# A change to a kernel

A Trainium2 kernel in Tile for eight cores. Each change is traced through the code before it is run; then its result is given, and at the end why.

## The inputs

From the reference program:

~~~python
kernel_name = 'mk_flamingo_gated_d2_seqx_r8_3b3645'
~~~

The reference program's inputs, by name, type and shape, before any split over the cores:

~~~text
x: bfloat16 [16, 100, 128]
ctx_1024: bfloat16 [16, 1444, 128]
g_xattn: bfloat16 [2]
g_ffn: bfloat16 [2]
L0_xattn_ln_m_w: bfloat16 [128]
L0_xattn_ln_m_b: bfloat16 [128]
L0_xattn_ln_l_w: bfloat16 [128]
L0_xattn_ln_l_b: bfloat16 [128]
L0_xattn_Wq: bfloat16 [128, 512]
L0_xattn_Wkv: bfloat16 [128, 1024]
L0_xattn_Wout: bfloat16 [512, 128]
L0_ffn_weight: bfloat16 [128, 128]
L0_ffn_aux_weight1: bfloat16 [128, 128]
L0_ffn_aux_weight2: bfloat16 [128, 128]
L0_ffn_bias: bfloat16 [128]
L1_xattn_Wq: bfloat16 [1024, 128]
L1_xattn_Wk: bfloat16 [1024, 128]
L1_xattn_Wv: bfloat16 [1024, 128]
L1_xattn_Wo: bfloat16 [128, 1024]
L1_xattn_bo: bfloat16 [128]
L1_ffn_W_in: bfloat16 [128, 128]
L1_ffn_in_norm_w: bfloat16 [128]
L1_ffn_Wr: bfloat16 [8, 128]
L1_ffn_expert_bias: bfloat16 [8]
L1_ffn_Wg: bfloat16 [8, 512, 128]
L1_ffn_Wu: bfloat16 [8, 512, 128]
L1_ffn_Wd: bfloat16 [8, 128, 512]
L1_ffn_enorm_w: bfloat16 [8, 128]
L1_ffn_out_norm_w: bfloat16 [128]
L1_ffn_W_out: bfloat16 [128, 128]
~~~

## The kernel

This version passes the check below.

~~~python
from concourse import mybir
F32 = mybir.dt.float32
BF = mybir.dt.bfloat16
AF = mybir.ActivationFunctionType
ALU = mybir.AluOpType
AX = mybir.AxisListType
NB = 2
NT = 100
D = 128
NK = 1444
MAIN = 1408
TAIL = NK - MAIN
NE = 8
FF = 512
EPS = 1e-5
REPS = 1.1920928955078125e-07
CORES = ("core_a", "core_b", "hbm")
def input_shard_spec():
    return {"x": (CORES, None, None), "ctx_1024": (CORES, None, None)}
def kernel(tc, ins, outs):
    nc = tc.nc
    with (
        tc.sbuf_pool(name="const", bufs=1) as cp,
        tc.sbuf_pool(name="work", bufs=2) as wk,
        tc.sbuf_pool(name="probs", bufs=6) as pp,
        tc.psum_pool(name="ps_s", bufs=2) as ps_s,
        tc.psum_pool(name="ps_o", bufs=2) as ps_o,
        tc.psum_pool(name="ps_m", bufs=2) as ps_m,
        nc.allow_low_precision(reason="bf16 matmul operands"),
    ):
        Kernel(tc, ins, outs[0], cp, wk, pp, ps_s, ps_o, ps_m).run()
class Fillers:
    def __init__(self):
        self.q = []
    def add(self, *gens):
        self.q.extend(gens)
    def advance(self, n):
        while n > 0 and self.q:
            try:
                next(self.q[0])
                n -= 1
            except StopIteration:
                self.q.pop(0)
    def drain(self):
        self.advance(10**9)
class Kernel:
    def __init__(self, tc, ins, out, cp, wk, pp, ps_s, ps_o, ps_m):
        self.tc, self.nc, self.ins, self.out = tc, tc.nc, ins, out
        self.cp, self.wk, self.pp = cp, wk, pp
        self.ps_s, self.ps_o, self.ps_m = ps_s, ps_o, ps_m
        self.fill = Fillers()
    def m(self, shape, name, dtype=F32):
        return self.ps_m.tile(shape, dtype, tag="m", name=name)
    def s2(self, name):
        return self.ps_s.tile([128, 2, 512], F32, tag="s", name=name)
    def raw_col(self, name, eng):
        raw = self.cp.tile([128, 1], BF, name=name + "_raw")
        eng.dma_start(out=raw[:], in_=self.ins[name].rearrange("(d o) -> d o", o=1))
        return raw
    def row(self, name, n, eng):
        t = self.cp.tile([128, n], BF, name=name + "_r")
        src = self.ins[name]
        src = src[:, :].flatten() if len(src.shape) > 1 else src[:]
        eng.dma_start(out=t[:], in_=src.partition_broadcast(128))
        return t
    def cvt(self, r, name):
        t = self.cp.tile([128, 1], F32, name=name)
        self.nc.vector.tensor_copy(out=t[:], in_=r[:])
        return t
    def load_ctx(self, b, eng, a, c):
        ctx = self.ins["ctx_1024"]
        if a < 11:
            eng.dma_start(
                out=self.ctx[b][:, a:c, :], in_=ctx[b, 0:MAIN, :].rearrange("(p j) d -> p j d", j=11)[:, a:c, :]
            )
        else:
            eng.dma_start(out=self.ctx[b][0:TAIL, 11, :], in_=ctx[b, MAIN:NK, :])
    def load_w1(self, n, eng):
        t = self.cp.tile([128, 8, D], BF, name="w1" + n)
        eng.dma_start(out=t[:], in_=self.ins["L1_xattn_" + n].rearrange("(k p) d -> p k d", p=128))
        self.w1[n] = t
    def startup(self):
        from concourse.masks import make_identity
        nc, cp, ins = self.nc, self.cp, self.ins
        sp, act, dve = nc.sync, nc.scalar, nc.vector
        names = {"wl": "L0_xattn_ln_l_w", "bl": "L0_xattn_ln_l_b", "wm": "L0_xattn_ln_m_w", "bm": "L0_xattn_ln_m_b"}
        self.idf = cp.tile([128, 128], F32, name="idf")
        make_identity(nc, self.idf[:])
        self.mhalf = cp.tile([128, 16], F32, name="mhalf")
        dve.memset(self.mhalf[:], -0.5)
        self.ctx = [cp.tile([128, 12, D], BF, name=f"ctx{b}") for b in range(NB)]
        self.ctxT = [cp.tile([128, 12, D], BF, name=f"ctxT{b}") for b in range(NB)]
        for b in range(NB):
            dve.memset(self.ctx[b][:, 11, :], 0.0)
        self.qTm = cp.tile([128, NB, 2, 4, NT], BF, name="qTm")
        for i in range(2):
            nc.gpsimd.memset(self.qTm[64 - 64 * i : 128 - 64 * i, :, i, :, :], 0.0)
        self.x100 = cp.tile([NT, NB, D], BF, name="x100")
        sp.dma_start(out=self.x100[:], in_=ins["x"].rearrange("b t d -> t b d"))
        self.load_ctx(0, act, 0, 4)
        self.wkv0 = cp.tile([128, 1024], BF, name="wkv0")
        sp.dma_start(out=self.wkv0[:], in_=ins["L0_xattn_Wkv"][:, :])
        raw = {"wm": self.raw_col(names["wm"], act)}
        self.wq0 = cp.tile([128, 512], BF, name="wq0")
        sp.dma_start(out=self.wq0[:], in_=ins["L0_xattn_Wq"][:, :])
        raw["wl"] = self.raw_col(names["wl"], act)
        raw["bl"] = self.raw_col(names["bl"], sp)
        self.load_ctx(0, act, 4, 11)
        self.load_ctx(0, sp, 11, 12)
        self.wm_r = self.row(names["wm"], D, sp)
        self.bm_r = self.row(names["bm"], D, sp)
        raw["bm"] = self.raw_col(names["bm"], sp)
        self.wl_r = self.row(names["wl"], D, sp)
        self.bl_r = self.row(names["bl"], D, sp)
        self.load_ctx(1, sp, 0, 11)
        self.load_ctx(1, sp, 11, 12)
        self.w1 = {}
        self.load_w1("Wq", sp)
        self.load_w1("Wk", sp)
        self.gx = self.row("g_xattn", 2, sp)
        self.gf = self.row("g_ffn", 2, sp)
        self.mvl = cp.tile([NT, NB, 2], F32, name="mv_lat")
        self.r2 = cp.tile([NT, NB], F32, name="r2")
        self.z = cp.tile([NT, NB, D], BF, name="zlat")
        self.lq = cp.tile([128, NB, NT], BF, name="lq")
        self.lk = cp.tile([128, NB, NT], BF, name="lk")
        self.kT = cp.tile([128, NB, 4, NT], BF, name="kT")
        self.qw = cp.tile([128, NB, 8, NT], BF, name="qw")
        self.lat = cp.tile([NT, NB, D], BF, name="lat")
        self.lat_stats(0)
        self.idb = cp.tile([128, 128], BF, name="idb")
        dve.tensor_copy(out=self.idb[:], in_=self.idf[:])
        self.ctx_stats(0, 0)
        self.ctx_transpose(0, 0, act.copy)
        self.wm_c = self.cvt(raw["wm"], "wm_c")
        wc = cp.tile([128, 128], BF, name="wc")
        dve.tensor_scalar(out=wc[:], in0=self.idf[:], scalar1=-1.0 / 128, scalar2=self.wm_c[:], op0=ALU.add, op1=ALU.mult)
        self.wkT = cp.tile([128, 4, D], BF, name="wkT")
        t = self.m([128, 4, D], "wkT_ps")
        for k in range(4):
            nc.tensor.matmul(t[:, k, :], lhsT=self.wkv0[:, k * 128 : (k + 1) * 128], rhs=wc[:], start=True, stop=True)
        act.copy(out=self.wkT[:], in_=t[:])
        self.lat_z(0)
        self.wl_c = self.cvt(raw["wl"], "wl_c")
        self.bl_c = self.cvt(raw["bl"], "bl_c")
        for _ in self.lat_q(0):
            pass
        self.ctx_values(0, 0, dve)
        self.ctx_transpose(0, 4, act.copy)
        self.ctx_stats(0, 4)
        self.bm_c = self.cvt(raw["bm"], "bm_c")
        self.bd = cp.tile([128, 1], F32, name="bd")
        dve.tensor_tensor(out=self.bd[:], in0=self.bl_c[:], in1=self.bm_c[:], op=ALU.subtract)
    def late_loads(self):
        nc, cp, ins = self.nc, self.cp, self.ins
        sp = nc.sync
        self.wout0 = cp.tile([128, 4, D], BF, name="wout0")
        sp.dma_start(out=self.wout0[:], in_=ins["L0_xattn_Wout"].rearrange("(k p) d -> p k d", p=128))
        self.f0 = []
        for i, n in enumerate(("L0_ffn_weight", "L0_ffn_aux_weight1", "L0_ffn_aux_weight2")):
            t = cp.tile([128, D], BF, name=f"f0_{i}")
            sp.dma_start(out=t[:], in_=ins[n][:, :])
            self.f0.append(t)
        self.fb0 = cp.tile([128, D], BF, name="fb0")
        nc.gpsimd.memset(self.fb0[:], 0.0)
        sp.dma_start(out=self.fb0[0:1, :], in_=ins["L0_ffn_bias"].rearrange("(o d) -> o d", o=1))
        bo_raw = self.raw_col("L1_xattn_bo", sp)
        self.load_w1("Wv", sp)
        self.woT1 = cp.tile([128, 8, D], BF, name="woT1")
        sp.dma_start_transpose(out=self.woT1[:], in_=ins["L1_xattn_Wo"][:, :])
        inw_raw = self.raw_col("L1_ffn_in_norm_w", sp)
        onw_raw = self.raw_col("L1_ffn_out_norm_w", sp)
        self.win = cp.tile([128, D], BF, name="win")
        sp.dma_start(out=self.win[:], in_=ins["L1_ffn_W_in"][:, :])
        self.wr = cp.tile([128, D], BF, name="wr")
        nc.gpsimd.memset(self.wr[:], 0.0)
        sp.dma_start(out=self.wr[0:NE, :], in_=ins["L1_ffn_Wr"][:, :])
        self.eb_r = self.row("L1_ffn_expert_bias", NE, sp)
        self.enw_r = self.row("L1_ffn_enorm_w", NE * D, sp)
        self.woutT = cp.tile([128, 1, D], BF, name="woutT")
        sp.dma_start_transpose(out=self.woutT[:], in_=ins["L1_ffn_W_out"][:, :])
        self.wgT = cp.tile([128, 1, NE * FF], BF, name="wgT")
        sp.dma_start_transpose(out=self.wgT[:], in_=ins["L1_ffn_Wg"].rearrange("e f d -> (e f) d"))
        self.wuT = cp.tile([128, 1, NE * FF], BF, name="wuT")
        sp.dma_start_transpose(out=self.wuT[:], in_=ins["L1_ffn_Wu"].rearrange("e f d -> (e f) d"))
        self.wdT = cp.tile([128, 4, NE * D], BF, name="wdT")
        sp.dma_start_transpose(out=self.wdT[:], in_=ins["L1_ffn_Wd"].rearrange("e d f -> (e d) f"))
        self.late_raw = dict(bo=bo_raw, inw=inw_raw, onw=onw_raw)
    def late_consts(self):
        nc, cp = self.nc, self.cp
        self.ones = cp.tile([128, 128], BF, name="ones")
        nc.gpsimd.memset(self.ones[:], 1.0)
        self.sel = cp.tile([128, 256], BF, name="sel")
        nc.gpsimd.memset(self.sel[:], 0.0)
        nc.gpsimd.memset(self.sel[:, 127:128], 1.0)
        self.erow = cp.tile([128, 16, 128], BF, name="erow")
        nc.gpsimd.tensor_copy(out=self.erow[:], in_=self.idf[:, 0:16].unsqueeze(2).to_broadcast([128, 16, 128]))
        self.rd = [cp.tile([128, NT], BF, name=f"rd{i}") for i in range(2)]
        self.nrd = 0
        for t in self.rd:
            nc.gpsimd.memset(t[:], 0.0)
        self.tgx = cp.tile([128, 2], F32, name="tgx")
        nc.scalar.activation(out=self.tgx[:], in_=self.gx[:], func=AF.Tanh)
        self.tgf = cp.tile([128, 2], F32, name="tgf")
        nc.scalar.activation(out=self.tgf[:], in_=self.gf[:], func=AF.Tanh)
    def moe_bufs(self):
        cp = self.cp
        self.oT1, self.x3T, self.hTb, self.hTf, self.actb, self.ow, self.sq = ([] for _ in range(7))
        for b in range(NB):
            for lst, name, shape, dt in (
                (self.oT1, "oT1", [128, 16, NT], BF), (self.x3T, "x3T", [128, NT], F32),
                (self.hTb, "hTb", [128, NT], BF), (self.hTf, "hTf", [128, NT], F32),
                (self.actb, "actb", [128, NE, 4, NT], BF), (self.ow, "ow", [128, NT], BF),
                (self.sq, "sq", [128, NT], BF),
            ):
                lst.append(cp.tile(shape, dt, name=f"{name}_{b}"))
    def rsqrt(self, dst, src, eps, scale=None):
        nc = self.nc
        p, n = src.shape[0], src.shape[1]
        if scale is None:
            nc.vector.tensor_scalar(out=dst, in0=src, scalar1=eps, scalar2=None, op0=ALU.add)
        else:
            nc.vector.tensor_scalar(out=dst, in0=src, scalar1=scale, scalar2=eps, op0=ALU.mult, op1=ALU.add)
        self.pow(dst)
    def pow(self, t):
        p, n = t.shape[0], t.shape[1]
        self.nc.gpsimd.tensor_tensor(out=t, in0=t, in1=self.mhalf[0:p, 0:n], op=ALU.pow)
    def stats(self, x, mv, tag):
        nc, wk = self.nc, self.wk
        st = wk.tile([128, 6], F32, name="st_" + tag, tag="st")
        p = x.shape[0]
        nc.vector.bn_stats(out=st[0:p, :], in_=x)
        nc.vector.bn_aggr(out=mv, in_=st[0:p, :])
    def norm_T(self, x, name):
        nc, wk = self.nc, self.wk
        mv = wk.tile([NT, 2], F32, name="mv_" + name, tag="mv")
        rs = wk.tile([NT, 1], F32, name="rs_" + name, tag="rs")
        self.stats(x, mv[:], name)
        self.rsqrt(rs[:], mv[:, 1:2], EPS)
        yield
        xn = wk.tile([NT, D], BF, name="xn", tag="xn")
        nc.vector.tensor_scalar(out=xn[:], in0=x, scalar1=mv[:, 0:1], scalar2=rs[:], op0=ALU.subtract, op1=ALU.mult)
        yield
        t = self.m([128, NT], "xT_ps", BF)
        nc.tensor.transpose(t[:], xn[:], self.idb[0:NT, 0:NT])
        xT = wk.tile([128, NT], BF, name="xT", tag="xT")
        nc.vector.tensor_copy(out=xT[:], in_=t[:])
        yield
        self.nT = xT
    def lat_stats(self, b):
        self.stats(self.x100[:, b, :], self.mvl[:, b, :], f"lat{b}")
        self.rsqrt(self.r2[:, b : b + 1], self.mvl[:, b, 1:2], EPS * EPS, scale=1.0 + EPS)
    def lat_z(self, b):
        self.nc.vector.tensor_scalar(
            out=self.z[:, b, :], in0=self.x100[:, b, :], scalar1=self.mvl[:, b, 0:1], scalar2=self.r2[:, b : b + 1],
            op0=ALU.subtract, op1=ALU.mult,
        )
    def lat_q(self, b):
        nc = self.nc
        zT = self.m([128, NT], "zT", BF)
        nc.tensor.transpose(zT[:], self.z[:, b, :], self.idb[0:NT, 0:NT])
        self.zT = zT
        nc.vector.tensor_scalar(
            out=self.lq[:, b, :], in0=zT[:], scalar1=self.wl_c[:], scalar2=self.bl_c[:], op0=ALU.mult, op1=ALU.add
        )
        yield
        t = self.m([128, 4, NT], "qT_ps")
        for k in range(4):
            nc.tensor.matmul(t[:, k, :], lhsT=self.wq0[:, k * 128 : (k + 1) * 128], rhs=self.lq[:, b, :], start=True, stop=True)
        nc.scalar.mul(out=self.qTm[0:64, b, 0, :, :], in_=t[0:64, :, :], mul=0.125)
        nc.vector.tensor_scalar(out=self.qTm[64:128, b, 1, :, :], in0=t[64:128, :, :], scalar1=0.125, scalar2=None, op0=ALU.mult)
        yield
        for i in range(2):
            t = self.m([128, 4, NT], "qw_ps")
            for k in range(4):
                nc.tensor.matmul(t[:, k, :], lhsT=self.wkT[:, k, :], rhs=self.qTm[:, b, i, k, :], start=True, stop=True)
            eng = (nc.scalar.copy, nc.vector.tensor_copy)[i]
            eng(out=self.qw[:, b, 4 * i : 4 * i + 4, :], in_=t[:])
            yield
    def lat_kv(self, b):
        nc = self.nc
        zT = self.m([128, NT], "zT", BF)
        nc.tensor.transpose(zT[:], self.z[:, b, :], self.idb[0:NT, 0:NT])
        nc.vector.tensor_scalar(
            out=self.lk[:, b, :], in0=zT[:], scalar1=self.wl_c[:], scalar2=self.bd[:], op0=ALU.mult, op1=ALU.add
        )
        yield
        t = self.m([128, 4, NT], "kT_ps")
        for k in range(4):
            nc.tensor.matmul(t[:, k, :], lhsT=self.wkv0[:, k * 128 : (k + 1) * 128], rhs=self.lk[:, b, :], start=True, stop=True)
        nc.vector.tensor_copy(out=self.kT[:, b, :, :], in_=t[:])
        yield
        nc.vector.tensor_tensor(out=self.lat[:, b, :], in0=self.z[:, b, :], in1=self.wl_r[0:NT, :], op=ALU.mult)
        nc.vector.tensor_tensor(out=self.lat[:, b, :], in0=self.lat[:, b, :], in1=self.bl_r[0:NT, :], op=ALU.add)
        yield
    def lat_b1(self):
        self.lat_stats(1)
        yield
        self.lat_z(1)
        yield
        yield from self.lat_q(1)
        yield from self.lat_kv(1)
    def ctx_transpose(self, b, j0, evac):
        nc = self.nc
        t = self.m([128, 4, 128], "cT_ps", BF)
        for j in range(j0, j0 + 4):
            nc.tensor.transpose(t[:, j - j0, :], self.ctx[b][:, j, :], self.idb[:])
        evac(out=self.ctxT[b][:, j0 : j0 + 4, :], in_=t[:])
    def ctx_stats(self, b, j0):
        cp = self.cp
        if not hasattr(self, "rstd"):
            self.rstd, self.vz, self.cmv = {}, {}, {}
        if b not in self.rstd:
            self.cmv[b] = cp.tile([128, 12, 2], F32, name=f"cmv{b}")
            self.rstd[b] = cp.tile([128, 12], F32, name=f"crs{b}")
            self.vz[b] = cp.tile([128, 12, D], BF, name=f"vz{b}")
        mv, rs = self.cmv[b], self.rstd[b]
        for j in range(j0, j0 + 4):
            self.stats(self.ctx[b][:, j, :], mv[:, j, :], f"c{b}")
        self.rsqrt(rs[:, j0 : j0 + 4], mv[:, j0 : j0 + 4, 1], EPS)
    def ctx_values(self, b, j0, eng):
        nc = self.nc
        mv, rs, v = self.cmv[b], self.rstd[b], self.vz[b]
        for j in range(j0, j0 + 4):
            nc.vector.tensor_scalar(
                out=v[:, j, :], in0=self.ctx[b][:, j, :], scalar1=mv[:, j, 0:1], scalar2=rs[:, j : j + 1],
                op0=ALU.subtract, op1=ALU.mult,
            )
        w = self.wm_r[:].unsqueeze(1).to_broadcast([128, 4, D])
        eng.tensor_tensor(out=v[:, j0 : j0 + 4, :], in0=v[:, j0 : j0 + 4, :], in1=w, op=ALU.mult)
        spans = [(j0, j0 + 4, 128)] if j0 < 8 else [(8, 11, 128), (11, 12, TAIL)]
        for a, c, p in spans:
            bb = self.bm_r[0:p, :].unsqueeze(1).to_broadcast([p, c - a, D])
            eng.tensor_tensor(out=v[0:p, a:c, :], in0=v[0:p, a:c, :], in1=bb, op=ALU.add)
    def ctx_gen(self, b, groups, eng):
        for j0 in groups:
            self.ctx_transpose(b, j0, self.nc.vector.tensor_copy)
            self.ctx_stats(b, j0)
            yield
            self.ctx_values(b, j0, eng)
            yield
    def ctx_values_gen(self, b, j0):
        self.ctx_values(b, j0, self.nc.vector)
        yield
    def prep_w0(self):
        nc, cp = self.nc, self.cp
        wvT = cp.tile([128, 4, D], BF, name="wvT")
        t = self.m([128, 4, D], "wvT_ps", BF)
        for k in range(4):
            nc.tensor.transpose(t[:, k, :], self.wkv0[:, 512 + k * 128 : 512 + (k + 1) * 128], self.idb[:])
        nc.vector.tensor_copy(out=wvT[:], in_=t[:])
        yield
        self.n0 = cp.tile([128, 8, D], BF, name="n0")
        for i in range(2):
            t = self.m([128, 4, D], "n0_ps")
            for k in range(4):
                sl = slice(64 * i, 64 * i + 64)
                nc.tensor.matmul(t[:, k, :], lhsT=wvT[sl, k, :], rhs=self.wout0[sl, k, :], start=True, stop=True)
            nc.vector.tensor_copy(out=self.n0[:, 4 * i : 4 * i + 4, :], in_=t[:])
            yield
        wT = cp.tile([128, 2, D], BF, name="ffT")
        t = self.m([128, 2, D], "ffT_ps", BF)
        nc.tensor.transpose(t[:, 0, :], self.f0[0][:], self.idb[:])
        nc.tensor.transpose(t[:, 1, :], self.f0[1][:], self.idb[:])
        nc.vector.tensor_copy(out=wT[:], in_=t[:])
        yield
        t = self.m([128, D], "a12_ps")
        nc.tensor.matmul(t[:], lhsT=wT[:, 1, :], rhs=self.f0[2][:], start=True, stop=True)
        a12 = cp.tile([128, D], BF, name="a12")
        nc.vector.tensor_copy(out=a12[:], in_=t[:])
        yield
        t = self.m([128, D], "wc0_ps")
        nc.tensor.matmul(t[:], lhsT=wT[:, 0, :], rhs=a12[:], start=True, stop=True)
        self.wc0 = cp.tile([128, D], BF, name="wc0")
        nc.vector.tensor_copy(out=self.wc0[:], in_=t[:])
        yield
    def heads1(self, dst, wa, wb, scale, name):
        nc = self.nc
        for i in range(2):
            sl = slice(64 * i, 64 * i + 64)
            for k0 in (0, 4):
                t = self.m([128, 4, D], name)
                for k in range(k0, k0 + 4):
                    nc.tensor.matmul(t[:, k - k0, :], lhsT=wa[sl, k, :], rhs=wb[sl, k, :], start=True, stop=True)
                o = dst[:, i * 8 + k0 : i * 8 + k0 + 4, :]
                if k0:
                    nc.scalar.mul(out=o, in_=t[:], mul=scale)
                else:
                    nc.vector.tensor_scalar(out=o, in0=t[:], scalar1=scale, scalar2=None, op0=ALU.mult)
                yield
    def prep_m1(self):
        self.m1 = self.cp.tile([128, 16, D], BF, name="m1")
        yield from self.heads1(self.m1, self.w1["Wq"], self.w1["Wk"], 0.125, "m1_ps")
        nc, cp = self.nc, self.cp
        self.bo_c = cp.tile([128, 1], F32, name="bo_c")
        nc.vector.tensor_scalar(out=self.bo_c[:], in0=self.late_raw["bo"][:], scalar1=self.tgx[:, 1:2], scalar2=None, op0=ALU.mult)
        yield
    def prep_n1(self):
        nc, cp = self.nc, self.cp
        self.n1 = cp.tile([128, 16, D], BF, name="n1")
        yield from self.heads1(self.n1, self.w1["Wv"], self.woT1, 1.0, "n1_ps")
        cen = cp.tile([128, D], BF, name="cen")
        nc.vector.tensor_scalar(out=cen[:], in0=self.idf[:], scalar1=-1.0 / 128, scalar2=None, op0=ALU.add)
        t = self.m([128, D], "winT_ps", BF)
        nc.tensor.transpose(t[:], self.win[:], self.idb[:])
        wiT = cp.tile([128, D], F32, name="wiT")
        nc.vector.tensor_copy(out=wiT[:], in_=t[:])
        cenf = cp.tile([128, D], F32, name="cenf")
        nc.vector.tensor_scalar(out=cenf[:], in0=self.idf[:], scalar1=-1.0 / 128, scalar2=None, op0=ALU.add)
        yield
        t = self.m([128, D], "cwin_ps")
        nc.tensor.matmul(t[:], lhsT=cenf[:], rhs=wiT[:], start=True, stop=True)
        self.cwin = cp.tile([128, D], F32, name="cwin")
        nc.vector.tensor_copy(out=self.cwin[:], in_=t[:])
        yield
        t = self.m([128, 128], "wrT_ps", BF)
        nc.tensor.transpose(t[:], self.wr[:], self.idb[:])
        self.wrT = cp.tile([128, NE], F32, name="wrT")
        nc.vector.tensor_copy(out=self.wrT[:], in_=t[:, 0:NE])
        self.inw_c = self.cvt(self.late_raw["inw"], "inw_c")
        self.onw_c = self.cvt(self.late_raw["onw"], "onw_c")
        yield
    def attend(self, steps, H, nq, oT):
        nc, wk, pp = self.nc, self.wk, self.pp
        hc = H // 2
        n = hc * nq
        ops = [self.ps_o.tile([128, n], F32, tag="o", name="o") for c in range(2)]
        accs = [
            wk.tile([128, 2, n], BF, name="accv", tag="accv"),
            wk.tile([128, 2, n], BF, name="accg", tag="accg"),
        ]
        last = len(steps) - 1
        pool_steps = {1, 4, 7, 10}
        groups = [[i for i in range(len(steps)) if i not in pool_steps], sorted(pool_steps)]
        P = {}
        def add(i):
            g = int(i in pool_steps)
            lst, acc, eng = groups[g], accs[g], (nc.vector, nc.gpsimd)[g]
            k = lst.index(i)
            r = steps[i]["rows"]
            if k == 1:
                eng.tensor_tensor(out=acc[:], in0=P[lst[0]][:], in1=P[i][:], op=ALU.add)
            elif k > 1:
                eng.tensor_tensor(out=acc[0:r], in0=acc[0:r], in1=P[i][0:r], op=ALU.add)
        def pv(i):
            st = steps[i]
            kr = st["v"].shape[0]
            for c in range(2):
                nc.tensor.matmul(ops[c][:], lhsT=st["v"], rhs=P[i][0:kr, c, :], start=(i == 0), stop=(i == last))
            add(i)
        for i, st in enumerate(steps):
            P[i] = pp.tile([128, 2, n], BF, name="P", tag="P")
            s = self.s2("s")
            m = st["out"]
            for c in range(2):
                st["score"](s[0:m, c, 0:n], c)
            kw = {} if st["scale"] is None else {"scale": st["scale"]}
            nc.scalar.activation(out=P[i][0:m, :, :], in_=s[0:m, :, 0:n], func=AF.Exp, **kw)
            if i > 0:
                pv(i - 1)
            yield
        pv(last)
        osb = wk.tile([128, 2, n], BF, name="osb", tag="osb")
        nc.scalar.copy(out=osb[:, 0, :], in_=ops[0][:])
        nc.vector.tensor_copy(out=osb[:, 1, :], in_=ops[1][:])
        def finish():
            dps = self.m([128, nq], "den")
            for g in range(2):
                for h in range(H):
                    nc.tensor.matmul(
                        dps[:], lhsT=self.sel[:, 127 - h : 255 - h],
                        rhs=accs[g][:].rearrange("p c n -> p (c n)")[:, h * nq : (h + 1) * nq],
                        start=(g == 0 and h == 0), stop=(g == 1 and h == H - 1),
                    )
            rd = self.rd[self.nrd % 2]
            self.nrd += 1
            nc.vector.reciprocal(out=rd[0:H, 0:nq], in_=dps[0:H, :])
            yield
            for c in range(2):
                r = self.m([128, n], "rbc")
                for h in range(hc):
                    nc.tensor.matmul(
                        r[:, h * nq : (h + 1) * nq], lhsT=self.erow[:, c * hc + h, :], rhs=rd[:, 0:nq], start=True, stop=True
                    )
                nc.vector.tensor_tensor(
                    out=oT[:, c * hc : (c + 1) * hc, :], in0=osb[:, c, :].rearrange("p (h q) -> p h q", h=hc),
                    in1=r[:].rearrange("p (h q) -> p h q", h=hc), op=ALU.mult,
                )
                yield
        self.fill.q.insert(0, finish())
    def attn0(self, b):
        nc = self.nc
        steps = []
        for j in range(12):
            def score(s, c, j=j):
                nc.tensor.matmul(s, lhsT=self.ctxT[b][:, j, :], rhs=self.qw[:, b, 4 * c : 4 * c + 4, :], start=True, stop=True)
            steps.append(dict(rows=128 if j < 11 else TAIL, out=128, score=score,
                              scale=self.rstd[b][:, j : j + 1], v=self.vz[b][:, j, :]))
        def score_lat(s, c):
            for k in range(4):
                nc.tensor.matmul(
                    s[:, k * NT : (k + 1) * NT], lhsT=self.kT[:, b, k, :],
                    rhs=self.qTm[:, b, c, k, :], start=True, stop=True,
                )
        steps.insert(11, dict(rows=NT, out=NT, score=score_lat, scale=None, v=self.lat[:, b, :]))
        self.oT0 = self.wk.tile([128, 8, NT], BF, name="oT0", tag="oT0")
        return self.attend(steps, 8, NT, self.oT0)
    def attn1(self, b, q0, q1):
        nc = self.nc
        steps = []
        for j in range(12):
            def score(s, c, j=j):
                nc.tensor.matmul(s, lhsT=self.ctxT[b][:, j, :], rhs=self.qw1[b][:, 8 * c : 8 * c + 8, q0:q1], start=True, stop=True)
            steps.append(dict(rows=128 if j < 11 else TAIL, out=128, score=score, scale=None, v=self.ctx[b][:, j, :]))
        return self.attend(steps, 16, q1 - q0, self.oT1[b][:, :, q0:q1])
    def post0(self, b, oT):
        nc, wk, cp = self.nc, self.wk, self.cp
        y = self.m([NT, D], "y0")
        for h in range(8):
            nc.tensor.matmul(y[:], lhsT=oT[:, h, :], rhs=self.n0[:, h, :], start=(h == 0), stop=(h == 7))
        x1 = wk.tile([NT, D], F32, name="x1", tag="x1")
        nc.vector.scalar_tensor_tensor(
            out=x1[:], in0=y[:], scalar=self.tgx[0:NT, 0:1], in1=self.x100[:, b, :], op0=ALU.mult, op1=ALU.add
        )
        yield
        yield from self.norm_T(x1[:], f"f{b}")
        h = self.m([NT, D], "h0")
        nc.tensor.matmul(h[:], lhsT=self.nT[:], rhs=self.wc0[:], start=True, stop=False)
        nc.tensor.matmul(h[:], lhsT=self.ones[:, 0:NT], rhs=self.fb0[:], start=False, stop=True)
        th = wk.tile([NT, D], F32, name="th", tag="th")
        nc.scalar.activation(out=th[:], in_=h[:], func=AF.Tanh)
        yield
        x2 = wk.tile([NT, D], F32, name="x2", tag="x2")
        nc.vector.scalar_tensor_tensor(out=x2[:], in0=th[:], scalar=self.tgf[0:NT, 0:1], in1=x1[:], op0=ALU.mult, op1=ALU.add)
        yield
        yield from self.norm_T(x2[:], f"q{b}")
        if not hasattr(self, "qw1"):
            self.qw1, self.x2T = {}, {}
        self.qw1[b] = qw = cp.tile([128, 16, NT], BF, name=f"qw1_{b}")
        qT = self.nT
        for h0 in range(0, 16, 4):
            t = self.m([128, 4, NT], "qw1_ps")
            for k in range(4):
                nc.tensor.matmul(t[:, k, :], lhsT=self.m1[:, h0 + k, :], rhs=qT[:], start=True, stop=True)
            nc.vector.tensor_copy(out=qw[:, h0 : h0 + 4, :], in_=t[:])
            yield
        t = self.m([128, NT], "x2T_ps")
        nc.tensor.transpose(t[:], x2[:], self.idf[0:NT, 0:NT])
        self.x2T[b] = x2T = cp.tile([128, NT], F32, name=f"x2T_{b}")
        nc.vector.tensor_scalar(out=x2T[:], in0=t[:], scalar1=self.bo_c[:], scalar2=None, op0=ALU.add)
        yield
    def chain(self, b):
        nc, wk = self.nc, self.wk
        n, q = NT, slice(0, NT)
        oT, x3T, hTb, hTf = (l[b] for l in (self.oT1, self.x3T, self.hTb, self.hTf))
        yT = self.m([128, n], "yT")
        for h in range(16):
            nc.tensor.matmul(yT[:], lhsT=self.n1[:, h, :], rhs=oT[:, h, q], start=(h == 0), stop=(h == 15))
        nc.vector.scalar_tensor_tensor(
            out=x3T[:, q], in0=yT[:], scalar=self.tgx[:, 1:2], in1=self.x2T[b][:, q], op0=ALU.mult, op1=ALU.add
        )
        yield
        u = self.m([NT, D], "u")
        nc.tensor.matmul(u[:], lhsT=x3T[:], rhs=self.cwin[:], start=True, stop=True)
        xt = self.m([NT, D], "x3n")
        nc.tensor.transpose(xt[:], x3T[:], self.idf[:])
        usb = wk.tile([NT, D], F32, name="usb", tag="usb")
        nc.vector.tensor_copy(out=usb[:], in_=u[:])
        ss = wk.tile([NT, 1], F32, name="ss", tag="ss")
        junk = wk.tile([NT, D], BF, name="junk", tag="junk")
        nc.scalar.activation(out=junk[:], in_=u[:], func=AF.Square, accum_out=ss[:])
        mv = wk.tile([NT, 2], F32, name="mv3", tag="mv")
        self.stats(xt[:], mv[:], "m")
        x3 = wk.tile([NT, D], F32, name="x3", tag="x3")
        nc.vector.tensor_copy(out=x3[:], in_=xt[:])
        rs = wk.tile([NT, 1], F32, name="rsh", tag="rsh")
        nc.vector.tensor_scalar(out=rs[:], in0=mv[:, 1:2], scalar1=REPS, scalar2=REPS * EPS, op0=ALU.mult, op1=ALU.add)
        nc.vector.scalar_tensor_tensor(out=rs[:], in0=ss[:], scalar=1.0 / 128, in1=rs[:], op0=ALU.mult, op1=ALU.add)
        self.pow(rs[:])
        yield
        dh = wk.tile([NT, NT], F32, name="dh", tag="dh")
        nc.vector.tensor_scalar(out=dh[:, 0:n], in0=self.idf[0:NT, q], scalar1=rs[:], scalar2=None, op0=ALU.mult)
        yield
        hT = self.m([128, n], "hT_ps")
        nc.tensor.matmul(hT[:], lhsT=usb[:], rhs=dh[:, 0:n], start=True, stop=True)
        nc.vector.tensor_scalar(out=hTb[:, q], in0=hT[:], scalar1=self.inw_c[:], scalar2=None, op0=ALU.mult)
        nc.scalar.mul(out=hTf[:, q], in_=hT[:], mul=self.inw_c[:])
        yield
        gate = wk.tile([NT, NE], F32, name="gate", tag="gate")
        lg = self.m([NT, NE], "lg")
        nc.tensor.matmul(lg[:], lhsT=hTf[:], rhs=self.wrT[:], start=True, stop=True)
        lb = wk.tile([NT, NE], F32, name="lb", tag="lb")
        nc.vector.tensor_tensor(out=lb[:], in0=lg[:], in1=self.eb_r[0:NT, :], op=ALU.add)
        top = wk.tile([NT, NE], F32, name="top", tag="top")
        nc.vector.max(out=top[:], in_=lb[:])
        mk = wk.tile([NT, NE], F32, name="mk", tag="mk")
        nc.vector.tensor_scalar(out=mk[:], in0=lb[:], scalar1=top[:, 1:2], scalar2=None, op0=ALU.is_ge)
        ml = wk.tile([NT, NE], F32, name="ml", tag="ml")
        sm = wk.tile([NT, 1], F32, name="sm", tag="sm")
        nc.vector.scalar_tensor_tensor(out=ml[:], in0=lg[:], scalar=-0.5, in1=mk[:], op0=ALU.mult, op1=ALU.mult)
        nc.vector.tensor_reduce(out=sm[:], in_=ml[:], axis=AX.X, op=ALU.add)
        tg = wk.tile([NT, NE], F32, name="tg", tag="tg")
        nc.scalar.activation(out=tg[:], in_=lg[:], func=AF.Tanh, bias=sm[:])
        nc.vector.scalar_tensor_tensor(out=gate[:], in0=tg[:], scalar=1.0, in1=mk[:], op0=ALU.add, op1=ALU.mult)
        self.moe_in[b] = (gate, x3)
        yield
    def moe(self, b):
        nc, wk = self.nc, self.wk
        n, q = NT, slice(0, NT)
        hTb, actb, ow, sq = (l[b] for l in (self.hTb, self.actb, self.ow, self.sq))
        gate, x3 = self.moe_in[b]
        oss = wk.tile([NT, NE], F32, name="oss", tag="oss")
        co = wk.tile([NT, NE], F32, name="co", tag="co")
        rw = wk.tile([NT, NE, D], BF, name="rw", tag="rw")
        dg = wk.tile([NT, NE, NT], BF, name="dg", tag="dg")
        eps = REPS
        def gu(e):
            t = self.s2("gu")
            for i, w in enumerate((self.wgT, self.wuT)):
                for k in range(4):
                    o = e * FF + k * 128
                    nc.tensor.matmul(t[:, i, k * n : (k + 1) * n], lhsT=w[:, 0, o : o + 128], rhs=hTb[:, q], start=True, stop=True)
            g3, u3 = (t[:, i, 0 : 4 * n].rearrange("p (k t) -> p k t", k=4) for i in range(2))
            a = wk.tile([128, 4, n], F32, name="am", tag="am")
            nc.scalar.activation(out=a[:], in_=g3, func=AF.Silu)
            nc.vector.tensor_tensor(out=actb[:, e, :, q], in0=a[:], in1=u3, op=ALU.mult)
        oe = {}
        def down(e):
            if e % 4 == 0:
                oe[e // 4] = self.ps_o.tile([NT, 4, D], F32, tag="o", name="oe")
            t = oe[e // 4]
            for k in range(4):
                nc.tensor.matmul(t[:, e % 4, :], lhsT=actb[:, e, k, :], rhs=self.wdT[:, k, e * D : (e + 1) * D], start=(k == 0), stop=(k == 3))
            j2 = wk.tile([NT, D], BF, name="junk2", tag="junk2")
            nc.scalar.activation(out=j2[:], in_=t[:, e % 4, :], func=AF.Square, accum_out=oss[:, e : e + 1])
            nc.vector.tensor_tensor(out=rw[:, e, :], in0=t[:, e % 4, :], in1=self.enw_r[0:NT, e * D : (e + 1) * D], op=ALU.mult)
        def coef(a, c):
            self.rsqrt(co[:, a:c], oss[:, a:c], eps, scale=1.0 / 128)
            nc.vector.tensor_tensor(out=co[:, a:c], in0=gate[:, a:c], in1=co[:, a:c], op=ALU.mult)
            for e in range(a, c):
                nc.vector.tensor_scalar(out=dg[:, e, 0:n], in0=self.idb[0:NT, q], scalar1=co[:, e : e + 1], scalar2=None, op0=ALU.mult)
        gu(0)
        yield
        gu(1)
        yield
        for e in range(NE):
            down(e)
            if e + 2 < NE:
                gu(e + 2)
            if e == 3:
                coef(0, 4)
            if e == 6:
                coef(4, 7)
            yield
        coef(7, 8)
        yield
        o = self.m([128, n], "moT")
        for e in range(NE):
            nc.tensor.matmul(o[:], lhsT=rw[:, e, :], rhs=dg[:, e, 0:n], start=(e == 0), stop=(e == NE - 1))
        nc.vector.tensor_scalar(out=ow[:, q], in0=o[:], scalar1=self.onw_c[:], scalar2=None, op0=ALU.mult)
        nc.scalar.activation(out=sq[:, q], in_=o[:], func=AF.Square)
        yield
        s2 = self.m([NT, 1], "s2")
        nc.tensor.matmul(s2[:], lhsT=sq[:], rhs=self.ones[:, 0:1], start=True, stop=True)
        sh = self.m([NT, D], "shat")
        nc.tensor.matmul(sh[:], lhsT=ow[:], rhs=self.woutT[:, 0, :], start=True, stop=True)
        ro = wk.tile([NT, 1], F32, name="ro", tag="ro")
        self.rsqrt(ro[:], s2[:], 4 * REPS, scale=1.0 / 128)
        nc.vector.tensor_scalar(out=ro[:], in0=ro[:], scalar1=self.tgf[0:NT, 1:2], scalar2=None, op0=ALU.mult)
        yield
        nc.vector.scalar_tensor_tensor(out=self.mine[:, b, :], in0=sh[:], scalar=ro[:], in1=x3[:], op0=ALU.mult, op1=ALU.add)
        yield
    def stage(self, main, rate):
        owed = 0.0
        for _ in main:
            owed += rate
            k = int(owed)
            owed -= k
            self.fill.advance(k)
    def run(self):
        tc, nc, cp, fill = self.tc, self.nc, self.cp, self.fill
        self.mine = cp.tile([NT, NB, D], BF, name="mine")
        every = cp.tile([NT, 8, NB * D], BF, name="every")
        ET = mybir.EngineType
        with tc.manual_schedule(engines={ET.SP, ET.PE, ET.DVE, ET.Activation, ET.Pool}):
            self.startup()
        self.late_consts()
        self.late_loads()
        self.moe_bufs()
        self.moe_in = {}
        fill.add(
            self.ctx_values_gen(0, 4), self.ctx_gen(0, (8,), nc.vector), self.lat_kv(0), self.lat_b1(), self.prep_w0(),
            self.ctx_gen(1, (0, 4, 8), nc.gpsimd), self.prep_m1(),
        )
        self.stage(self.attn0(0), 2.5)
        fill.drain()
        fill.add(self.post0(0, self.oT0))
        self.stage(self.attn0(1), 1.2)
        fill.drain()
        fill.add(self.post0(1, self.oT0), self.prep_n1())
        self.stage(self.attn1(0, 0, 50), 1.5)
        self.stage(self.attn1(0, 50, 100), 1.5)
        fill.drain()
        fill.add(self.chain(0))
        self.stage(self.attn1(1, 0, 50), 1.0)
        self.stage(self.attn1(1, 50, 100), 1.0)
        tail = Fillers()
        fill.drain()
        tail.add(self.moe(0))
        for _ in self.chain(1):
            tail.advance(2)
        tail.add(self.moe(1))
        tail.drain()
        mine = self.mine[:].rearrange("p g d -> p (g d)")
        with tc.collective(replica_groups=[list(range(8))], shared_outs=[every[:]], sems=1) as cc:
            (recv,) = cc.sems
            cc.remote_dma_broadcast_einops(every[:], mine, remote_sem=recv, repeat="R p f -> S p R f")
            cc.wait_inc(recv, 16, acquire=[every[:]])
        nc.sync.dma_start(
            out=self.out.rearrange("(r g) p d -> p r g d", r=8, g=NB),
            in_=every[:].rearrange("p r (g d) -> p r g d", g=NB),
        )
~~~

## The check

Each version is built for the chip and then run in the instruction-level simulator with its race detector on. The run must end, and the outputs must be finite and agree with the reference within bounds. A version can fail by a data race, a semaphore race, a deadlock, NaN or inf, wrong values, a read of memory that it has not written, or a refusal by the build. The simulator fills memory that was never written with NaN and refuses most reads of bytes that still belong to an earlier tile. Tile gives a tile its slot at its first write; tiles of one tag take their slots in the order in which the code first writes them, while other ready work may be reordered; a deadlock over slots is found when the kernel is built. The race detector takes semaphore waits and drains, with what follows from them, as order. Queue order serves between TensorE's matmuls and transposes, except in the row-tile case below; on another engine it does not order a compute instruction's write after an earlier compute instruction's read, whatever the distance. It also counts as data races, when nothing orders them, two engines on one PSUM bank and 32-partition quadrant, reads included; two matmuls from different row tiles of one tiling mode into one bank and quadrant; and two Pool instructions in which different Q7 cores both read or both write the same 16 partitions, the cores being counted from each operand's start partition. A wait on an engine's compute instruction covers its earlier compute instructions. Most reads of SBUF or PSUM bytes last written under another tensor's name are refused, padding included.

## Change 1, to the kernel above

~~~diff
--- before.py
+++ after.py
@@ -43,6 +43,15 @@
                 self.q.pop(0)
     def drain(self):
         self.advance(10**9)
+def mix(*gens):
+    gens = list(gens)
+    while gens:
+        for g in list(gens):
+            try:
+                next(g)
+                yield
+            except StopIteration:
+                gens.remove(g)
 class Kernel:
     def __init__(self, tc, ins, out, cp, wk, pp, ps_s, ps_o, ps_m):
         self.tc, self.nc, self.ins, self.out = tc, tc.nc, ins, out
@@ -65,7 +74,7 @@
         return t
     def cvt(self, r, name):
         t = self.cp.tile([128, 1], F32, name=name)
-        self.nc.vector.tensor_copy(out=t[:], in_=r[:])
+        self.nc.gpsimd.tensor_copy(out=t[:], in_=r[:])
         return t
     def load_ctx(self, b, eng, a, c):
         ctx = self.ins["ctx_1024"]
@@ -98,27 +107,27 @@
         self.x100 = cp.tile([NT, NB, D], BF, name="x100")
         sp.dma_start(out=self.x100[:], in_=ins["x"].rearrange("b t d -> t b d"))
         self.load_ctx(0, act, 0, 4)
+        raw = {"wm": self.raw_col(names["wm"], act)}
         self.wkv0 = cp.tile([128, 1024], BF, name="wkv0")
         sp.dma_start(out=self.wkv0[:], in_=ins["L0_xattn_Wkv"][:, :])
-        raw = {"wm": self.raw_col(names["wm"], act)}
         self.wq0 = cp.tile([128, 512], BF, name="wq0")
         sp.dma_start(out=self.wq0[:], in_=ins["L0_xattn_Wq"][:, :])
-        raw["wl"] = self.raw_col(names["wl"], act)
+        raw["wl"] = self.raw_col(names["wl"], sp)
         raw["bl"] = self.raw_col(names["bl"], sp)
-        self.load_ctx(0, act, 4, 11)
+        self.load_ctx(0, sp, 4, 11)
         self.load_ctx(0, sp, 11, 12)
         self.wm_r = self.row(names["wm"], D, sp)
         self.bm_r = self.row(names["bm"], D, sp)
         raw["bm"] = self.raw_col(names["bm"], sp)
+        self.load_ctx(1, sp, 0, 11)
+        self.load_ctx(1, sp, 11, 12)
         self.wl_r = self.row(names["wl"], D, sp)
         self.bl_r = self.row(names["bl"], D, sp)
-        self.load_ctx(1, sp, 0, 11)
-        self.load_ctx(1, sp, 11, 12)
-        self.w1 = {}
-        self.load_w1("Wq", sp)
-        self.load_w1("Wk", sp)
         self.gx = self.row("g_xattn", 2, sp)
         self.gf = self.row("g_ffn", 2, sp)
+        self.w1 = {}
+        warm = cp.tile([128, 1], F32, name="warm")
+        act.activation(out=warm[:], in_=self.mhalf[:, 0:1], func=AF.Exp)
         self.mvl = cp.tile([NT, NB, 2], F32, name="mv_lat")
         self.r2 = cp.tile([NT, NB], F32, name="r2")
         self.z = cp.tile([NT, NB, D], BF, name="zlat")
@@ -127,33 +136,50 @@
         self.kT = cp.tile([128, NB, 4, NT], BF, name="kT")
         self.qw = cp.tile([128, NB, 8, NT], BF, name="qw")
         self.lat = cp.tile([NT, NB, D], BF, name="lat")
-        self.lat_stats(0)
         self.idb = cp.tile([128, 128], BF, name="idb")
+        self.ctx_alloc(0)
+        self.ctx_alloc(1)
+        st = cp.tile([NT, 6], F32, name="st_x0")
+        dve.bn_stats(out=st[:], in_=self.x100[:, 0, :])
         dve.tensor_copy(out=self.idb[:], in_=self.idf[:])
-        self.ctx_stats(0, 0)
+        dve.bn_aggr(out=self.mvl[:, 0, :], in_=st[:])
+        self.bn(0, 0)
+        self.rsqrt(self.r2[:, 0:1], self.mvl[:, 0, 1:2], EPS * EPS, scale=1.0 + EPS)
         self.ctx_transpose(0, 0, act.copy)
-        self.wm_c = self.cvt(raw["wm"], "wm_c")
+        self.bn(0, 1)
+        self.bn(0, 2)
+        self.wm_c, self.wl_c, self.bl_c = (self.cvt(raw[k], k + "_c") for k in ("wm", "wl", "bl"))
+        self.lat_z(0)
         wc = cp.tile([128, 128], BF, name="wc")
         dve.tensor_scalar(out=wc[:], in0=self.idf[:], scalar1=-1.0 / 128, scalar2=self.wm_c[:], op0=ALU.add, op1=ALU.mult)
+        q = self.lat_q(0)
+        next(q)
+        self.bn(0, 3)
+        self.aggr(0, 0)
         self.wkT = cp.tile([128, 4, D], BF, name="wkT")
         t = self.m([128, 4, D], "wkT_ps")
         for k in range(4):
             nc.tensor.matmul(t[:, k, :], lhsT=self.wkv0[:, k * 128 : (k + 1) * 128], rhs=wc[:], start=True, stop=True)
         act.copy(out=self.wkT[:], in_=t[:])
-        self.lat_z(0)
-        self.wl_c = self.cvt(raw["wl"], "wl_c")
-        self.bl_c = self.cvt(raw["bl"], "bl_c")
-        for _ in self.lat_q(0):
+        next(q)
+        self.ctx_transpose(0, 4, act.copy)
+        for j in range(4, 6):
+            self.bn(0, j)
+        for _ in q:
             pass
-        self.ctx_values(0, 0, dve)
-        self.ctx_transpose(0, 4, act.copy)
-        self.ctx_stats(0, 4)
         self.bm_c = self.cvt(raw["bm"], "bm_c")
         self.bd = cp.tile([128, 1], F32, name="bd")
-        dve.tensor_tensor(out=self.bd[:], in0=self.bl_c[:], in1=self.bm_c[:], op=ALU.subtract)
+        nc.gpsimd.tensor_tensor(out=self.bd[:], in0=self.bl_c[:], in1=self.bm_c[:], op=ALU.subtract)
+        self.ctx_values(0, 0, dve)
+        for j in range(6, 8):
+            self.bn(0, j)
+        self.aggr(0, 4)
+        self.ctx_transpose(0, 8, act.copy)
     def late_loads(self):
         nc, cp, ins = self.nc, self.cp, self.ins
         sp = nc.sync
+        self.load_w1("Wq", sp)
+        self.load_w1("Wk", sp)
         self.wout0 = cp.tile([128, 4, D], BF, name="wout0")
         sp.dma_start(out=self.wout0[:], in_=ins["L0_xattn_Wout"].rearrange("(k p) d -> p k d", p=128))
         self.f0 = []
@@ -290,8 +316,8 @@
             nc.tensor.matmul(t[:, k, :], lhsT=self.wkv0[:, k * 128 : (k + 1) * 128], rhs=self.lk[:, b, :], start=True, stop=True)
         nc.vector.tensor_copy(out=self.kT[:, b, :, :], in_=t[:])
         yield
-        nc.vector.tensor_tensor(out=self.lat[:, b, :], in0=self.z[:, b, :], in1=self.wl_r[0:NT, :], op=ALU.mult)
-        nc.vector.tensor_tensor(out=self.lat[:, b, :], in0=self.lat[:, b, :], in1=self.bl_r[0:NT, :], op=ALU.add)
+        nc.gpsimd.tensor_tensor(out=self.lat[:, b, :], in0=self.z[:, b, :], in1=self.wl_r[0:NT, :], op=ALU.mult)
+        nc.gpsimd.tensor_tensor(out=self.lat[:, b, :], in0=self.lat[:, b, :], in1=self.bl_r[0:NT, :], op=ALU.add)
         yield
     def lat_b1(self):
         self.lat_stats(1)
@@ -306,18 +332,24 @@
         for j in range(j0, j0 + 4):
             nc.tensor.transpose(t[:, j - j0, :], self.ctx[b][:, j, :], self.idb[:])
         evac(out=self.ctxT[b][:, j0 : j0 + 4, :], in_=t[:])
+    def ctx_alloc(self, b):
+        cp = self.cp
+        if b == 0:
+            self.rstd, self.vz, self.cmv, self.cst = {}, {}, {}, {}
+        self.cst[b] = cp.tile([128, 12, 6], F32, name=f"cst{b}")
+        self.cmv[b] = cp.tile([128, 12, 2], F32, name=f"cmv{b}")
+        self.rstd[b] = cp.tile([128, 12], F32, name=f"crs{b}")
+        self.vz[b] = cp.tile([128, 12, D], BF, name=f"vz{b}")
+    def bn(self, b, j):
+        self.nc.vector.bn_stats(out=self.cst[b][:, j, :], in_=self.ctx[b][:, j, :])
+    def aggr(self, b, j0):
+        for j in range(j0, j0 + 4):
+            self.nc.vector.bn_aggr(out=self.cmv[b][:, j, :], in_=self.cst[b][:, j, :])
+        self.rsqrt(self.rstd[b][:, j0 : j0 + 4], self.cmv[b][:, j0 : j0 + 4, 1], EPS)
     def ctx_stats(self, b, j0):
-        cp = self.cp
-        if not hasattr(self, "rstd"):
-            self.rstd, self.vz, self.cmv = {}, {}, {}
-        if b not in self.rstd:
-            self.cmv[b] = cp.tile([128, 12, 2], F32, name=f"cmv{b}")
-            self.rstd[b] = cp.tile([128, 12], F32, name=f"crs{b}")
-            self.vz[b] = cp.tile([128, 12, D], BF, name=f"vz{b}")
-        mv, rs = self.cmv[b], self.rstd[b]
         for j in range(j0, j0 + 4):
-            self.stats(self.ctx[b][:, j, :], mv[:, j, :], f"c{b}")
-        self.rsqrt(rs[:, j0 : j0 + 4], mv[:, j0 : j0 + 4, 1], EPS)
+            self.bn(b, j)
+        self.aggr(b, j0)
     def ctx_values(self, b, j0, eng):
         nc = self.nc
         mv, rs, v = self.cmv[b], self.rstd[b], self.vz[b]
@@ -332,12 +364,14 @@
         for a, c, p in spans:
             bb = self.bm_r[0:p, :].unsqueeze(1).to_broadcast([p, c - a, D])
             eng.tensor_tensor(out=v[0:p, a:c, :], in0=v[0:p, a:c, :], in1=bb, op=ALU.add)
-    def ctx_gen(self, b, groups, eng):
+    def ctx_gen(self, b, groups, transpose=True):
+        nc = self.nc
         for j0 in groups:
-            self.ctx_transpose(b, j0, self.nc.vector.tensor_copy)
+            if transpose:
+                self.ctx_transpose(b, j0, nc.vector.tensor_copy)
             self.ctx_stats(b, j0)
             yield
-            self.ctx_values(b, j0, eng)
+            self.ctx_values(b, j0, nc.vector)
             yield
     def ctx_values_gen(self, b, j0):
         self.ctx_values(b, j0, self.nc.vector)
@@ -348,7 +382,7 @@
         t = self.m([128, 4, D], "wvT_ps", BF)
         for k in range(4):
             nc.tensor.transpose(t[:, k, :], self.wkv0[:, 512 + k * 128 : 512 + (k + 1) * 128], self.idb[:])
-        nc.vector.tensor_copy(out=wvT[:], in_=t[:])
+        nc.scalar.copy(out=wvT[:], in_=t[:])
         yield
         self.n0 = cp.tile([128, 8, D], BF, name="n0")
         for i in range(2):
@@ -356,7 +390,7 @@
             for k in range(4):
                 sl = slice(64 * i, 64 * i + 64)
                 nc.tensor.matmul(t[:, k, :], lhsT=wvT[sl, k, :], rhs=self.wout0[sl, k, :], start=True, stop=True)
-            nc.vector.tensor_copy(out=self.n0[:, 4 * i : 4 * i + 4, :], in_=t[:])
+            nc.scalar.copy(out=self.n0[:, 4 * i : 4 * i + 4, :], in_=t[:])
             yield
         wT = cp.tile([128, 2, D], BF, name="ffT")
         t = self.m([128, 2, D], "ffT_ps", BF)
@@ -374,7 +408,7 @@
         self.wc0 = cp.tile([128, D], BF, name="wc0")
         nc.vector.tensor_copy(out=self.wc0[:], in_=t[:])
         yield
-    def heads1(self, dst, wa, wb, scale, name):
+    def heads1(self, dst, wa, wb, name):
         nc = self.nc
         for i in range(2):
             sl = slice(64 * i, 64 * i + 64)
@@ -383,14 +417,12 @@
                 for k in range(k0, k0 + 4):
                     nc.tensor.matmul(t[:, k - k0, :], lhsT=wa[sl, k, :], rhs=wb[sl, k, :], start=True, stop=True)
                 o = dst[:, i * 8 + k0 : i * 8 + k0 + 4, :]
-                if k0:
-                    nc.scalar.mul(out=o, in_=t[:], mul=scale)
-                else:
-                    nc.vector.tensor_scalar(out=o, in0=t[:], scalar1=scale, scalar2=None, op0=ALU.mult)
+                eng = nc.scalar.copy if k0 else nc.vector.tensor_copy
+                eng(out=o, in_=t[:])
                 yield
     def prep_m1(self):
         self.m1 = self.cp.tile([128, 16, D], BF, name="m1")
-        yield from self.heads1(self.m1, self.w1["Wq"], self.w1["Wk"], 0.125, "m1_ps")
+        yield from self.heads1(self.m1, self.w1["Wq"], self.w1["Wk"], "m1_ps")
         nc, cp = self.nc, self.cp
         self.bo_c = cp.tile([128, 1], F32, name="bo_c")
         nc.vector.tensor_scalar(out=self.bo_c[:], in0=self.late_raw["bo"][:], scalar1=self.tgx[:, 1:2], scalar2=None, op0=ALU.mult)
@@ -398,7 +430,7 @@
     def prep_n1(self):
         nc, cp = self.nc, self.cp
         self.n1 = cp.tile([128, 16, D], BF, name="n1")
-        yield from self.heads1(self.n1, self.w1["Wv"], self.woT1, 1.0, "n1_ps")
+        yield from self.heads1(self.n1, self.w1["Wv"], self.woT1, "n1_ps")
         cen = cp.tile([128, D], BF, name="cen")
         nc.vector.tensor_scalar(out=cen[:], in0=self.idf[:], scalar1=-1.0 / 128, scalar2=None, op0=ALU.add)
         t = self.m([128, D], "winT_ps", BF)
@@ -430,7 +462,7 @@
             wk.tile([128, 2, n], BF, name="accg", tag="accg"),
         ]
         last = len(steps) - 1
-        pool_steps = {1, 4, 7, 10}
+        pool_steps = {1, 4, 7} if H == 16 else {2, 5, 8}
         groups = [[i for i in range(len(steps)) if i not in pool_steps], sorted(pool_steps)]
         P = {}
         def add(i):
@@ -460,18 +492,19 @@
                 pv(i - 1)
             yield
         pv(last)
+        if pool_steps:
+            nc.vector.tensor_tensor(out=accs[0][:], in0=accs[0][:], in1=accs[1][:], op=ALU.add)
         osb = wk.tile([128, 2, n], BF, name="osb", tag="osb")
         nc.scalar.copy(out=osb[:, 0, :], in_=ops[0][:])
         nc.vector.tensor_copy(out=osb[:, 1, :], in_=ops[1][:])
         def finish():
             dps = self.m([128, nq], "den")
-            for g in range(2):
-                for h in range(H):
-                    nc.tensor.matmul(
-                        dps[:], lhsT=self.sel[:, 127 - h : 255 - h],
-                        rhs=accs[g][:].rearrange("p c n -> p (c n)")[:, h * nq : (h + 1) * nq],
-                        start=(g == 0 and h == 0), stop=(g == 1 and h == H - 1),
-                    )
+            acc = accs[0][:].rearrange("p c n -> p (c n)")
+            for h in range(H):
+                nc.tensor.matmul(
+                    dps[:], lhsT=self.sel[:, 127 - h : 255 - h], rhs=acc[:, h * nq : (h + 1) * nq],
+                    start=(h == 0), stop=(h == H - 1),
+                )
             rd = self.rd[self.nrd % 2]
             self.nrd += 1
             nc.vector.reciprocal(out=rd[0:H, 0:nq], in_=dps[0:H, :])
@@ -511,7 +544,7 @@
         for j in range(12):
             def score(s, c, j=j):
                 nc.tensor.matmul(s, lhsT=self.ctxT[b][:, j, :], rhs=self.qw1[b][:, 8 * c : 8 * c + 8, q0:q1], start=True, stop=True)
-            steps.append(dict(rows=128 if j < 11 else TAIL, out=128, score=score, scale=None, v=self.ctx[b][:, j, :]))
+            steps.append(dict(rows=128 if j < 11 else TAIL, out=128, score=score, scale=0.125, v=self.ctx[b][:, j, :]))
         return self.attend(steps, 16, q1 - q0, self.oT1[b][:, :, q0:q1])
     def post0(self, b, oT):
         nc, wk, cp = self.nc, self.wk, self.cp
@@ -689,15 +722,14 @@
         self.moe_bufs()
         self.moe_in = {}
         fill.add(
-            self.ctx_values_gen(0, 4), self.ctx_gen(0, (8,), nc.vector), self.lat_kv(0), self.lat_b1(), self.prep_w0(),
-            self.ctx_gen(1, (0, 4, 8), nc.gpsimd), self.prep_m1(),
+            self.ctx_values_gen(0, 4), self.ctx_gen(0, (8,), False), self.lat_kv(0), self.lat_b1(),
+            self.ctx_gen(1, (0, 4)), self.prep_w0(),
         )
-        self.stage(self.attn0(0), 2.5)
+        self.stage(self.attn0(0), 2.0)
+        fill.add(self.ctx_gen(1, (8,)), mix(self.post0(0, self.oT0), self.prep_m1()))
+        self.stage(self.attn0(1), 2.0)
         fill.drain()
-        fill.add(self.post0(0, self.oT0))
-        self.stage(self.attn0(1), 1.2)
-        fill.drain()
-        fill.add(self.post0(1, self.oT0), self.prep_n1())
+        fill.add(mix(self.post0(1, self.oT0), self.prep_n1()))
         self.stage(self.attn1(0, 0, 50), 1.5)
         self.stage(self.attn1(0, 50, 100), 1.5)
         fill.drain()
~~~

### Trace

1. Hunks in diff order.
- `mix`: a new round-robin generator.
- `cvt`: the copy moves to gpsimd.
- `startup` loads: several move from the ACT queue to SP, `Wq`/`Wk` of layer 1 go to `late_loads`, and a `warm` tile with an Exp is added.
- `startup` body: `ctx_alloc`, `bn` and `aggr` replace `ctx_stats`, `lat_q(0)` is stepped by hand, `bd` moves to gpsimd, and `ctx_transpose(0, 8, act.copy)` is added.
- `lat_kv`: the two `lat` operations move to gpsimd.
- Statistics use new tiles `cst{b}`; `ctx_gen` gains `transpose`.
- `prep_w0`: evacuations of `wvT` and `n0` move to scalar.
- `heads1` loses `scale`; `attn1` gains `scale=0.125`.
- `attend`: new `pool_steps`, the accumulators are joined on Vector, and `finish` uses one group.
- `run`: new filler lists, rates and drains.

2. Startup PSUM, tag "m", two slots. Do the hand-stepped generators create a circular wait? First writes run cT(0,0), zT, wkT, qT, cT(0,4), qw0, qw1, cT(0,8). wkT needs cT(0,0) released by `act.copy`; qT needs zT released by the Vector write of `lq`; cT(0,4) needs wkT released by its ACT copy; qw0 needs both qT evacuations. ACT runs copy cT0, warm, copy wkT, mul qT, copy cT4, copy qw0, copy cT8. PE runs the same tiles in the same order. Each release is written before the first write that needs it, and each engine keeps that order, so no cycle forms.

3. Pool against Vector in startup. Vector's `lat_z(0)` waits for the pow of `r2`; Pool's order is identity, memsets, pow r2, three `cvt`, pow of aggr(0,0), `cvt` bm, `bd`, pow of aggr(0,4). Does Pool ever wait for something that Vector issues later? The `cvt`s wait only on DMAs. The pow of aggr(0,0) waits on its Vector add, which stands after `wc` and `lq`; these need `idf`, `wm_c`, `wl_c`, `bl_c` and `r2`, all earlier on Pool. Acyclic.

4. Operand legality of moved Pool work. `cvt` reads bf16 SBUF and writes fp32 SBUF; `bd` reads two fp32 columns; `lat` reads `z`, `wl_r[0:NT]` and `bl_r[0:NT]`. None is PSUM, which Pool cannot touch by the Trainium skill's "PSUM — Partial Sum Buffer". Core numbering: all of these start at partition 0, so in `bd` each core reads the column its own `cvt` wrote, and the in-place second `lat` operation stays on the same cores. The memset of `qTm` that starts at 64 counts its cores from 64, so against Pool writes of the same partitions that start at 0 it needs order, whatever the bytes. Dependencies remain tile accesses that the framework synchronizes.

5. Who writes the new statistics? `bn(0, 0)` to `bn(0, 3)` fill `cst0[:, 0..3, :]` before `aggr(0, 0)`; `bn` 4–5 and 6–7 precede `aggr(0, 4)`. Group 8 comes from `ctx_gen(0, (8,), False)`, which skips only the transpose, and `ctx_transpose(0, 8, act.copy)` has already written `ctxT[0][:, 8:12]`. Its source column 11 is memset to zero and loaded on 36 rows by `load_ctx(0, sp, 11, 12)`. `ctx_alloc(1)` makes the b=1 tiles before any use. `warm` reads `mhalf`, memset earlier. `st_x0` holds NT rows, exactly what `bn_aggr` reads. Growth is two tiles of 288 bytes per partition and a few columns.

6. First stage without a drain. Yields: ctx_values_gen 1, ctx_gen(0) 2, lat_kv(0) 3, lat_b1 2+4+3=9, ctx_gen(1,(0,4)) 4, prep_w0 1+2+1+1+1=6; total 25. `attn0(0)` yields 13 times at 2.0, so 26 advances. Is all of it traced before `attn0(1)`? The 25th advance closes prep_w0, the 26th pops it and empties the queue. Within attn0(0): after step 0 the values of group 4 and the statistics of group 8 are out; after step 1 the values of group 8; after step 2 `kT` and `lat`, needed at step 11. Writers come first.

7. Second stage. On its last next, attn0(0) runs `self.fill.q.insert(0, finish())`; the queue becomes finish (3), ctx_gen(1,(8,)) (2), mix. Group 8 of b=1 is needed at step 8; by then 16 advances have happened and five suffice. `self.oT0` in the `mix` call is evaluated before `attn0(1)` rebinds it, and `finish` fills it ahead of post0's first matmul.

8. `m1` inside mix: is it read before written? post0(0) alternates with prep_m1. prep_m1's turns 1–4 write slices 0–3, 4–7, 8–11 and 12–15 of each listing order, and turn 5 writes `bo_c`. post0 reads `m1` only after 1+3+1+1+3 = 9 yields, in its tenth turn. `bo_c` is read later still. The sum 3+2+14+5 = 24 fits within 26 advances. `self.nT` is set by one post0 at a time, since `fill.drain()` separates the two.

9. "m" slots in mix: does either generator hold a PSUM tile over a yield? In post0, `norm_T`, `heads1` and `prep_n1`, each tile is evacuated before its yield, so at most one is live per turn. Row tiles: `heads1` uses K halves 0–63 and 64–127, each group in its own tile, and a slot passes on only after an ACT or Vector read; that wait orders the two row tiles, as it does for `n0` with its ACT copy.

10. `attend`. H=8: Vector list [0,1,3,4,6,7,9,10,11,12], Pool list [2,5,8]. At i=1 the sum P0+P1 writes all 128 rows; steps 11 and 12 add 100 and 36 rows. Pool: P2+P5 full, then 8. H=16: Vector [0,2,3,5,6,8,9,10,11], Pool [1,4,7]; k==1 lands on 2 and 4, full rows, and the tail 11 stays in the Vector list. All covered once. P, six slots: P2 is released by add(5), written in step 6, and P8 is written in step 8; P1 is released by add(4) in step 5, and P7 is written in step 7. Earlier in both cases.

11. Join: `accs[0] += accs[1]` is traced after `pv(last)`, so all adds precede it, and both operands start at partition 0. `finish` reads only `accs[0]`, with start at h=0 and stop at h=H-1. Accumulator tags hold the previous and current attend, two slots, and each finish is traced before a third begins. One more bf16 rounding on per-row sums is small.

12. Scale: `m1` loses 0.125 and the Exp takes it as an immediate; a power of two shifts exponents exactly. `n1` had scale 1.0. `load_w1` runs in `late_loads`, after `self.w1 = {}`, before any heads1.

13. Third stage: mix(post0(1), prep_n1) has 14+7 = 21 yields; attn1(0,0,50) gives 18, finish is inserted ahead, and the rest follows before the drain. `n1` is first used in chain(0), after it.

14. Weighing: no fault found. The riskiest new access is attn0(1)'s use of group 8 and lat_b1's results without a drain; the 25-against-26 count at `self.stage(self.attn0(0), 2.0)`, with ctx_gen(1,(8,)) five advances into the next stage, closes it. The forecast is a pass.

Verdict before the run: it passes the check (chance of passing: 88 in 100).

### Result

The version passed the check.

## Why change 1 passed

A near version read memory that it had not written, or went out of bounds:

~~~text
concourse.bass_interp.WorkerFailure: Worker process crashed during simulation: 1 (exit code 1), 2 (exit code 1), 3 (exit code 1), 4 (exit code 1), 5 (exit code 1), 6 (exit code 1), 7 (exit code 1), 8 (exit code 1)
Worker 1 raised RuntimeError: Attempt to read data for sbuf tensor oT0_613 (id: 118) accessed memory that's uninitialized
(The other workers' errors are in this exception's `raised`, and on stderr.)
~~~

From that version to this one:

~~~diff
--- before.py
+++ after.py
@@ -547,6 +547,4 @@
             steps.append(dict(rows=128 if j < 11 else TAIL, out=128, score=score, scale=0.125, v=self.ctx[b][:, j, :]))
         return self.attend(steps, 16, q1 - q0, self.oT1[b][:, :, q0:q1])
-    def post0_gen(self, b):
-        yield from self.post0(b, self.oT0)
     def post0(self, b, oT):
         nc, wk, cp = self.nc, self.wk, self.cp
@@ -729,8 +727,8 @@
         )
         self.stage(self.attn0(0), 2.0)
-        fill.add(self.ctx_gen(1, (8,)), mix(self.post0_gen(0), self.prep_m1()))
+        fill.add(self.ctx_gen(1, (8,)), mix(self.post0(0, self.oT0), self.prep_m1()))
         self.stage(self.attn0(1), 2.0)
         fill.drain()
-        fill.add(mix(self.post0_gen(1), self.prep_n1()))
+        fill.add(mix(self.post0(1, self.oT0), self.prep_n1()))
         self.stage(self.attn1(0, 0, 50), 1.5)
         self.stage(self.attn1(0, 50, 100), 1.5)
~~~

The easiest place to break was the buffer handed to `post0` for batch 0. `attn0` is a plain function: calling it rebinds `self.oT0` to a new tile and returns a generator.

In `fill.add(self.ctx_gen(1, (8,)), mix(self.post0(0, self.oT0), self.prep_m1()))` the argument is evaluated at once, before `self.stage(self.attn0(1), 2.0)` makes the call. So `post0` keeps attn0(0)'s tile. The `finish` of attn0(0) sits at the queue's head, with 3 yields, then `ctx_gen(1, (8,))` with 2. `post0` starts on the sixth advance, when that tile is full.

The near version wrapped the call in `post0_gen`, whose `yield from self.post0(b, self.oT0)` reads the attribute only at the first `next`. By then attn0(1) had rebound it. Its new tile is filled only by attn0(1)'s own `finish`, inserted after that attention's last step. The message, "sbuf tensor oT0_613 ... uninitialized", fits that; it does not name the reader, likely the `y0` matmuls. `post0_gen(1)` would have been harmless, since `attn1` does not rebind `oT0`.

The rule that a generator's body runs at the first `next`, while call arguments are evaluated at the call, is Python's and visible in the code; the message supplies the refusal of unwritten bytes.

On a chip. No chip run of this version is shown, and a pass in the simulator leaves that open.

The trace in hindsight. Step 7 decided it: "evaluated before `attn0(1)` rebinds it", with `finish` ahead of `post0`. Its counts hold: 3+2 yields precede the sixth advance, and 3+2+14+5 = 24 stays under 26. Step 14 ranked the group 8 access as riskiest, although the near version broke at the `oT0` binding.

One statement is false. Step 2: "ACT runs copy cT0, warm, copy wkT". The `warm` Exp is written before `self.ctx_transpose(0, 0, act.copy)`, so it comes first, then copy cT0; the slot argument is unaffected. The pass settles, for this check, the slot order and the accumulator join.

To carry over. When a generator is queued before a later call rebinds an attribute it uses, check whether the attribute is read at the queuing call or inside the body at the first `next`, and which tile it then names.
